# A change to a kernel

A Trainium2 kernel in raw Bass. Each change is traced through the code before it is run; then its result is given, and at the end why.

## The inputs

The reference program's inputs, by name, type and shape:

~~~text
x: float32 [8, 128, 16, 16]
L0_conv_Wq: float32 [128, 128]
L0_conv_bq: float32 [128]
L0_conv_Wk: float32 [128, 128]
L0_conv_bk: float32 [128]
L0_conv_Wv: float32 [128, 128]
L0_conv_bv: float32 [128]
L1_conv_w_in: float32 [256, 128]
L1_conv_b_in: float32 [256]
L1_conv_dw_w: float32 [224, 1, 7, 7]
L1_conv_dw_b: float32 [224]
L1_conv_pw0_w: float32 [64, 32]
L1_conv_pw0_b: float32 [64]
L1_conv_pw1_w: float32 [128, 64]
L1_conv_pw1_b: float32 [128]
L1_conv_w_out: float32 [128, 128]
L1_conv_b_out: float32 [128]
~~~

## The kernel

This version passes the check below.

~~~python
from contextlib import ExitStack
import concourse.bass as bass
from concourse import mybir
F32 = mybir.dt.float32
ALU = mybir.AluOpType
ACT = mybir.ActivationFunctionType
AX_X = mybir.AxisListType.X
C = 128
B, H, W = 8, 16, 16
HW = H * W
NTOK = B * HW
S = 4
GN = 4
K = 7
PAD = K // 2
GC = C // H
PITCH = W + PAD
ROW = 160
BW = B * W
CH = 512
NCH = NTOK // CH
IPC = CH // HW
QUAD = 4
EPS = 1e-5
POOL_CHUNKS = (0, 1)
POOL_RESIDUAL = (2, 3)
ACT_IMAGES = (3, 5, 7)
WARM = (8, 3, 6, 8, 3, 3, 6)
HEAD_QUADS = (1, 2)
ACT_QUAD = 3
COUT = 16
PW0_AFTER = 8
OFF_BLOCK = -1e30
DIMS = (C // 4, C // 2, C)
NGR = [d // GC for d in DIMS]
G0 = [0, NGR[0], NGR[0] + NGR[1]]
NG = sum(NGR)
NQ = NG // QUAD
EARLY = [("wq", C), ("wk", C), ("wv", C), ("ident", C), ("offmask", C), ("blk", GC),
         ("bq", 1), ("bk", 1), ("bv", 1), ("b_inA", 1), ("b_inB", 1), ("pw0_b", 1), ("pw1_b", 1),
         ("b_out", 1), ("eps", 1), ("dw_b", NG)]
LATE = [("w_in", 2 * C), ("pw0", DIMS[1]), ("pw1", C), ("w_out", C)]
def columns(layout):
    at, out = 0, {}
    for name, n in layout:
        out[name] = (at, at + n)
        at += n
    return out, at
E_COL, E_N = columns(EARLY)
L_COL, L_N = columns(LATE)
def build(nc, x, gavg, early, late, taps, out):
    with ExitStack() as ctx:
        def sb(name, shape):
            return ctx.enter_context(nc.sbuf_tensor(name, shape, F32))
        def sem(name):
            return ctx.enter_context(nc.semaphore(name))
        x_sb = sb("x_sb", [C, B, H, W])
        x1 = sb("x1", [C, B, H, W])
        x1n = sb("x1n", [C, B, HW])
        g_sb = sb("g_sb", [C, C])
        e_sb = sb("e_sb", [C, E_N])
        l_sb = sb("l_sb", [C, L_N])
        taps_sb = sb("taps_sb", [C, NG, K, H])
        toep = sb("toep", [C, NG, K, GC, H])
        abcA = sb("abcA", [C, H, ROW])
        abcB = sb("abcB", [C, H, ROW])
        cin = sb("cin", [C, NG, ROW])
        cout = x1n[:, :, :].rearrange("p b n -> p (b n)").rearrange("p (g n) -> p g n", n=BW)
        dw = [sb("dw0", [C, H, BW]),
              x_sb[:, :, :, :].rearrange("p b h w -> p (b h w)").rearrange("p (h n) -> p h n", h=H),
              sb("dw2", [C, H, BW])]
        staged = sb("staged", [C, 2 * IPC, H, W])
        room = [[t[:, :, :].rearrange("p h n -> p (h n)"), 0] for t in (dw[0], dw[2])]
        def tmp(*shape):
            n = 1
            for d in shape:
                n *= d
            r = next(r for r in room if r[1] + n <= NTOK)
            at, r[1] = r[1], r[1] + n
            names = "abc"[:len(shape)]
            dims = {m: d for m, d in zip(names, shape)}
            return r[0][:, at:at + n].rearrange(f"p ({' '.join(names)}) -> p {' '.join(names)}", **dims)
        st = sb("st", [C, B, 6])
        colsum = tmp(B, H, S)
        sums = tmp(2, B, H)
        pairs = tmp(len(POOL_CHUNKS) * IPC, HW // 2)
        dev = sb("dev", [C, B, 2])
        dev2 = sb("dev2", [C, B, 2])
        vpart = sb("vpart", [C, B, 2])
        std = sb("std", [C, B])
        warm = sb("warm", [C, 3])
        a1 = sb("a1", [C, B])
        b1 = sb("b1", [C, B])
        scaled = tmp(2, B, H)
        normed = tmp(2, B, H)
        q_sb = tmp(C)
        k_sb = tmp(C)
        v_sb = tmp(C)
        score = tmp(C)
        nmax = sb("nmax", [C, 1])
        probs = tmp(C)
        rsum = sb("rsum", [C, 1])
        rinv = sb("rinv", [C, 1])
        pnorm = tmp(C)
        pT = tmp(C)
        o_sb = tmp(B, H)
        mdiff = sb("mdiff", [C, B])
        msum = sb("msum", [C, B])
        m2 = sb("m2", [C, B])
        rcen = tmp(B, H)
        rsq = sb("rsq", [C, B])
        within = sb("within", [C, B])
        yrow = tmp(B, H)
        ysum = sb("ysum", [C, B])
        yd = tmp(B, H)
        yd2 = tmp(B, H)
        yq = sb("yq", [C, B])
        v2 = sb("v2", [C, B])
        std2 = sb("std2", [C, B])
        a2 = sb("a2", [C, B])
        b2 = sb("b2", [C, B])
        bank = [ctx.enter_context(nc.psum_tensor(f"bank{i}", [C, CH], F32)) for i in range(8)]
        conv_bank = [bank[4], bank[5], bank[6]]
        psM, psV = bank[6], bank[7]
        psQ, psK, psVt, psS = bank[0], bank[1], bank[2], bank[3]
        psP, psO = bank[4], bank[0]
        unread = bank[5]
        def ecol(name, rows=C):
            a, b = E_COL[name]
            return e_sb[0:rows, a:b]
        def lcol(name, rows=C):
            a, b = L_COL[name]
            return l_sb[0:rows, a:b]
        x_in = [sem(f"x_in{i}") for i in range(NCH)]
        gavg_in, early_in, late_in = sem("gavg_in"), sem("early_in"), sem("late_in")
        taps_in = [sem(f"taps_in{i}") for i in range(3)]
        pairs_done, colsum_pool = sem("pairs_done"), sem("colsum_pool")
        stats_done, mean_ps, vpart_done, var_ps = sem("stats_done"), sem("mean_ps"), sem("vpart_done"), sem("var_ps")
        std_done, std2_done = sem("std_done"), sem("std2_done")
        normed_done, qk_ps, v_ps, q_done, k_done, v_done = (
            sem("normed_done"), sem("qk_ps"), sem("v_ps"), sem("q_done"), sem("k_done"), sem("v_done"))
        score_ps, score_done, exp_done, pnorm_done = sem("score_ps"), sem("score_done"), sem("exp_done"), sem("pnorm_done")
        pT_ps, pT_done, o_ps = sem("pT_ps"), sem("pT_done"), sem("o_ps")
        ysum_done, mean2_ps, v2_done, var2_ps = sem("ysum_done"), sem("mean2_ps"), sem("v2_done"), sem("var2_ps")
        affine_done = sem("affine_done")
        x1n_dve, x1n_act = sem("x1n_dve"), sem("x1n_act")
        inA_ps, inB_ps, inA_done, inB_done = sem("inA_ps"), sem("inB_ps"), sem("inA_done"), sem("inB_done")
        toep_dve, toep_pool, toep_act = sem("toep_dve"), sem("toep_pool"), sem("toep_act")
        o_done, x1_pool, x1_biased, staged_done = sem("o_done"), sem("x1_pool"), sem("x1_biased"), sem("staged_done")
        cin_in = [sem(f"cin_in{g}") for g in range(NG)]
        conv_ps, conv_done = sem("conv_ps"), sem("conv_done")
        dw_in = [sem(f"dw_in{i}") for i in range(3)]
        h0_done, pw0_ps, h1_done, pw1_ps, h2_done, out_ps = (
            sem("h0_done"), sem("pw0_ps"), sem("h1_done"), sem("pw1_ps"), sem("h2_done"), sem("out_ps"))
        y_done = [sem("y_pool"), sem("y_dve")]
        stored = sem("stored")
        dve_step = sem("dve_step")
        pads_done = sem("pads_done")
        x1n_need = []
        for k in range(NCH):
            upto = range((k + 1) * IPC)
            x1n_need.append((len([b for b in upto if b not in ACT_IMAGES]), len([b for b in upto if b in ACT_IMAGES])))
        def inner(t):
            return t[:, :, PAD:PAD + B * PITCH].rearrange("p h (b s) -> p b h s", s=PITCH)[:, :, :, 0:W]
        def pair(t, k):
            return t[:, :, k * IPC * W:(k + 1) * IPC * W]
        def toep_ready(q):
            if q in HEAD_QUADS:
                return toep_pool, HEAD_QUADS.index(q) + 1
            if q == ACT_QUAD:
                return toep_act, 1
            return toep_dve, len([i for i in range(q + 1) if i not in HEAD_QUADS and i != ACT_QUAD])
        block = ctx.enter_context(nc.Block())
        @block.sync
        def _(sp):
            for k in range(NCH):
                sp.dma_start(x_sb[:, k * IPC:(k + 1) * IPC, :, :].rearrange("c b h w -> c b (h w)"),
                             x[k * IPC:(k + 1) * IPC].rearrange("b c h w -> c b (h w)")).then_inc(x_in[k], 16)
            sp.dma_start(e_sb[:, :], early).then_inc(early_in, 16)
            for s in range(3):
                sp.dma_start(taps_sb[:, G0[s]:G0[s] + NGR[s]], taps[:, G0[s]:G0[s] + NGR[s]]).then_inc(taps_in[s], 16)
            sp.dma_start(l_sb[:, :], late).then_inc(late_in, 16)
            sp.wait_ge(pads_done, 1)
            for s, (tile, base, ready) in enumerate(((abcA, DIMS[0], inA_done), (abcA, 2 * DIMS[0], inA_done),
                                                     (abcB, 0, inB_done))):
                sp.wait_ge(ready, NCH)
                for j in range(NGR[s]):
                    g = G0[s] + j
                    sp.dma_start(cin[:, g, :], tile[base + j:base + j + NGR[s] * (GC - 1) + 1:NGR[s], :, :]
                                 ).then_inc(cin_in[g], 16)
            for k in range(NCH):
                sp.wait_ge(y_done[k // 2], k % 2 + 1)
                sp.dma_start(out[k * IPC:(k + 1) * IPC].rearrange("b c h w -> c b (h w)"),
                             x1[:, k * IPC:(k + 1) * IPC, :, :].rearrange("c b h w -> c b (h w)")
                             ).then_inc(stored, 16)
            sp.wait_ge(stored, 16 * NCH)
        @block.gpsimd
        def _(pool):
            for k in POOL_CHUNKS:
                im = slice(k * IPC, (k + 1) * IPC)
                pool.wait_ge(x_in[k], 16)
                xs = x_sb[:, im].rearrange("p b h w -> p (b h w)").rearrange("p (n s) -> p n s", s=2)
                nc.gpsimd.tensor_tensor(pairs[:, im], xs[:, :, 0], xs[:, :, 1], ALU.add).then_inc(pairs_done, 1)
                pool.wait_ge(pairs_done, k + 1)
                ps = pairs[:, im].rearrange("p b n -> p (b n)").rearrange("p (n s) -> p n s", s=2)
                nc.gpsimd.tensor_tensor(colsum[:, im].rearrange("p b h v -> p (b h v)"), ps[:, :, 0], ps[:, :, 1],
                                        ALU.add).then_inc(colsum_pool, 1)
            nc.gpsimd.memset(abcA[:, :, :], 0.0)
            nc.gpsimd.memset(abcB[:, :, :], 0.0).then_inc(pads_done, 1)
            pool.wait_ge(early_in, 16)
            for q in HEAD_QUADS:
                if (q + 1) * QUAD > G0[1]:
                    pool.wait_ge(taps_in[1], 16)
                for c in range(GC):
                    if q == HEAD_QUADS[-1] and c == GC // 2:
                        pool.wait_ge(o_done, 1)
                        for k in POOL_RESIDUAL:
                            im = slice(k * IPC, (k + 1) * IPC)
                            nc.gpsimd.tensor_tensor(
                                x1[:, im].rearrange("p b h w -> p (b h) w"),
                                x_sb[:, im].rearrange("p b h w -> p (b h) w"),
                                o_sb[:, im].rearrange("p b h -> p (b h)").unsqueeze(2).to_broadcast(
                                    [C, IPC * H, W]), ALU.add).then_inc(x1_pool, 1)
                    last = nc.gpsimd.tensor_scalar(
                        toep[:, q * QUAD:(q + 1) * QUAD, :, c, :], taps_sb[:, q * QUAD:(q + 1) * QUAD],
                        ecol("blk")[:, c:c + 1], 1.0, ALU.mult, ALU.mult)
                last.then_inc(toep_pool, 1)
            pool.wait_ge(x1n_dve, B - len(ACT_IMAGES))
            pool.wait_ge(x1n_act, len(ACT_IMAGES))
            pool.wait_ge(x1_pool, len(POOL_RESIDUAL))
            for k in range(NCH):
                im = slice(k * IPC, (k + 1) * IPC)
                nc.gpsimd.tensor_scalar(x1[:, im], x1[:, im], ecol("b_out"), 1.0, ALU.add, ALU.mult
                                        ).then_inc(x1_biased, 1)
            for g in range(G0[2]):
                s = 0 if g < G0[1] else 1
                j = g - G0[s]
                pool.wait_ge(conv_done, g + 1)
                pool.dma_start(dw[s][j:j + NGR[s] * (GC - 1) + 1:NGR[s], :, :], cout[:, g % COUT, :]
                               ).then_inc(dw_in[s], 16)
            pool.wait_ge(x1_biased, NCH)
            for k in range(2):
                im = slice(k * IPC, (k + 1) * IPC)
                pool.wait_ge(staged_done, k + 1)
                nc.gpsimd.tensor_tensor(x1[:, im], x1[:, im], staged[:, im], ALU.add).then_inc(y_done[0], 1)
        @block.scalar
        def _(act):
            act.dma_start(g_sb[:, :], gavg).then_inc(gavg_in, 16)
            act.wait_ge(gavg_in, 16)
            nc.scalar.activation(warm[:, 0:1], g_sb[:, 0:1], ACT.Sqrt)
            act.wait_ge(early_in, 16)
            act.wait_ge(var_ps, 1)
            nc.scalar.activation(std[:, :], psV[:, 0:B], ACT.Sqrt, bias=ecol("eps")).then_inc(std_done, 1)
            nc.scalar.activation(warm[:, 1:2], g_sb[:, 0:1], ACT.Exp)
            act.wait_ge(qk_ps, 1)
            nc.scalar.activation(q_sb[:, :], psQ[:, 0:C], ACT.Identity, bias=ecol("bq")).then_inc(q_done, 1)
            act.wait_ge(v_ps, 1)
            nc.scalar.copy(v_sb[:, :], psVt[:, 0:C]).then_inc(v_done, 1)
            act.wait_ge(score_done, 1)
            nc.scalar.activation(probs[:, :], score[:, :], ACT.Exp, bias=nmax[:, :], accum_out=rsum[:, :]
                                 ).then_inc(exp_done, 1)
            nc.scalar.activation(warm[:, 2:3], g_sb[:, 0:1], ACT.Sqrt)
            act.wait_ge(taps_in[2], 16)
            for c in range(GC):
                ins = nc.scalar.activation(toep[:, ACT_QUAD * QUAD:(ACT_QUAD + 1) * QUAD, :, c, :],
                                           taps_sb[:, ACT_QUAD * QUAD:(ACT_QUAD + 1) * QUAD], ACT.Copy,
                                           scale=ecol("blk")[:, c:c + 1])
            ins.then_inc(toep_act, 1)
            act.wait_ge(var2_ps, 1)
            nc.scalar.activation(std2[:, :], psV[:, 0:B], ACT.Sqrt, bias=ecol("eps"), scale=8.0 / (GN * HW)
                                 ).then_inc(std2_done, 1)
            act.wait_ge(affine_done, 1)
            for b in ACT_IMAGES:
                if b // IPC in POOL_RESIDUAL:
                    act.wait_ge(x1_pool, len(POOL_RESIDUAL))
                nc.scalar.activation(x1n[:, b, :], x1[:, b, :, :].rearrange("p h w -> p (h w)"), ACT.Identity,
                                     bias=b2[:, b:b + 1], scale=a2[:, b:b + 1]).then_inc(x1n_act, 1)
            act.wait_ge(pads_done, 1)
            for k in range(NCH):
                act.wait_ge(inA_ps, k + 1)
                nc.scalar.activation(inner(abcA)[:, k * IPC:(k + 1) * IPC],
                                     bank[k][:, :].rearrange("p (b h w) -> p b h w", b=IPC, h=H),
                                     ACT.Identity, bias=ecol("b_inA")).then_inc(inA_done, 1)
            def send_back(g):
                j = g - G0[2]
                act.wait_ge(conv_done, g + 1)
                act.dma_start(dw[2][j:j + NGR[2] * (GC - 1) + 1:NGR[2], :, :], cout[:, g % COUT, :]
                              ).then_inc(dw_in[2], 16)
            act.wait_ge(inB_ps, NCH)
            for g in range(NG):
                if g >= COUT:
                    s = max(i for i in range(3) if G0[i] <= g - COUT)
                    act.wait_ge(dw_in[s], 16 * NGR[s])
                act.wait_ge(conv_ps, g + 1)
                nc.scalar.activation(cout[:, g % COUT, :], conv_bank[g % 3][:, 0:BW], ACT.Identity,
                                     bias=ecol("dw_b")[:, g:g + 1]).then_inc(conv_done, 1)
                if g >= G0[2]:
                    send_back(g)
            for k in range(2):
                act.wait_ge(out_ps, k + 1)
                nc.scalar.copy(staged[:, k * IPC:(k + 1) * IPC],
                               bank[4 + k][:, :].rearrange("p (h b w) -> p b h w", h=H, b=IPC)
                               ).then_inc(staged_done, 1)
        @block.vector
        def _(dve):
            steps = [0]
            def link(ins):
                steps[0] += 1
                ins.then_inc(dve_step, 1)
                dve.wait_ge(dve_step, steps[0])
            def matrices(q):
                s = max(i for i in range(3) if G0[i] <= q * QUAD)
                dve.wait_ge(taps_in[s], 16)
                for c in range(GC):
                    ins = nc.vector.tensor_scalar(
                        toep[:, q * QUAD:(q + 1) * QUAD, :, c, :], taps_sb[:, q * QUAD:(q + 1) * QUAD],
                        ecol("blk")[:, c:c + 1], None, ALU.mult)
                ins.then_inc(toep_dve, 1)
            for k in range(NCH):
                dve.wait_ge(x_in[k], 16)
                for b in range(k * IPC, (k + 1) * IPC):
                    nc.vector.bn_stats(st[:, b, :], x_sb[:, b, :, :].rearrange("p h w -> p (h w)")
                                       ).then_inc(stats_done, 1)
            def column_sums(k):
                im = slice(k * IPC, (k + 1) * IPC)
                return nc.vector.tensor_reduce(
                    colsum[:, im], x_sb[:, im].rearrange("p b h (v s) -> p b h v s", s=S), AX_X, ALU.add)
            column_sums(2)
            dve.wait_ge(stats_done, B)
            dve.wait_ge(mean_ps, 1)
            link(nc.vector.tensor_tensor(dev[:, :, :], st[:, :, 1:6:3],
                                         psM[:, 0:B].unsqueeze(2).to_broadcast([C, B, 2]), ALU.subtract))
            link(nc.vector.tensor_tensor(dev2[:, :, :], dev[:, :, :], dev[:, :, :], ALU.mult))
            nc.vector.scalar_tensor_tensor(vpart[:, :, :], st[:, :, 2:6:3], 2.0 / HW, dev2[:, :, :],
                                           ALU.mult, ALU.add).then_inc(vpart_done, 1)
            link(column_sums(3))
            dve.wait_ge(colsum_pool, len(POOL_CHUNKS))
            link(nc.vector.tensor_reduce(
                sums[:, 0, :, :], colsum[:, :, :, :].rearrange("p b (u s) v -> p (b u) v s", s=S), AX_X, ALU.add))
            dve.wait_ge(std_done, 1)
            link(nc.vector.reciprocal(a1[:, :], std[:, :]))
            nc.vector.scalar_tensor_tensor(b1[:, :], psM[:, 0:B], -1.0, a1[:, :], ALU.mult, ALU.mult)
            def normalise(half):
                link(nc.vector.tensor_tensor(scaled[:, half, :, :], sums[:, half, :, :],
                                             a1[:, :].unsqueeze(2).to_broadcast([C, B, H]), ALU.mult))
                nc.vector.scalar_tensor_tensor(normed[:, half, :, :], scaled[:, half, :, :], 1.0 / H,
                                               b1[:, :].unsqueeze(2).to_broadcast([C, B, H]),
                                               ALU.mult, ALU.add).then_inc(normed_done, 1)
            normalise(0)
            link(nc.vector.tensor_reduce(sums[:, 1, :, :], colsum[:, :, :, :], AX_X, ALU.add))
            normalise(1)
            dve.wait_ge(early_in, 16)
            link(nc.vector.tensor_tensor(mdiff[:, :], st[:, :, 1], st[:, :, 4], ALU.subtract))
            nc.vector.tensor_tensor(msum[:, :], st[:, :, 1], st[:, :, 4], ALU.add)
            nc.vector.tensor_tensor(m2[:, :], st[:, :, 2], st[:, :, 5], ALU.add)
            dve.wait_ge(qk_ps, 2)
            nc.vector.tensor_scalar(k_sb[:, :], psK[:, 0:C], ecol("bk"), None, ALU.add).then_inc(k_done, 1)
            link(nc.vector.tensor_tensor(mdiff[:, :], mdiff[:, :], mdiff[:, :], ALU.mult))
            link(nc.vector.scalar_tensor_tensor(rcen[:, :, :], msum[:, :].unsqueeze(2).to_broadcast([C, B, H]),
                                                -W / 2.0, sums[:, 1, :, :], ALU.mult, ALU.add))
            dve.wait_ge(score_ps, 1)
            link(nc.vector.scalar_tensor_tensor(score[:, :], psS[:, 0:C], float(C) ** -0.5, ecol("offmask"),
                                                ALU.mult, ALU.add))
            nc.vector.tensor_reduce(nmax[:, :], score[:, :], AX_X, ALU.max, negate=True).then_inc(score_done, 1)
            link(nc.vector.scalar_tensor_tensor(m2[:, :], mdiff[:, :], HW / 4.0, m2[:, :], ALU.mult, ALU.add))
            link(nc.vector.tensor_tensor(rcen[:, :, :], rcen[:, :, :], rcen[:, :, :], ALU.mult))
            link(nc.vector.tensor_reduce(rsq[:, :], rcen[:, :, :], AX_X, ALU.add))
            link(nc.vector.scalar_tensor_tensor(within[:, :], rsq[:, :], -1.0 / W, m2[:, :], ALU.mult, ALU.add))
            nc.vector.tensor_scalar(within[:, :], within[:, :], 0.0, None, ALU.max)
            dve.wait_ge(exp_done, 1)
            link(nc.vector.reciprocal(rinv[:, :], rsum[:, :]))
            nc.vector.tensor_scalar(pnorm[:, :], probs[:, :], rinv[:, :], None, ALU.mult).then_inc(pnorm_done, 1)
            dve.wait_ge(pT_ps, 1)
            nc.vector.tensor_copy(pT[:, :], psP[:, 0:C]).then_inc(pT_done, 1)
            dve.wait_ge(o_ps, 1)
            nc.vector.tensor_scalar(o_sb[:, :, :].rearrange("p b h -> p (b h)"), psO[:, 0:C], ecol("bv"),
                                    float(W), ALU.add, ALU.mult).then_inc(o_done, 1)
            dve.wait_ge(o_done, 1)
            link(nc.vector.scalar_tensor_tensor(yrow[:, :, :], sums[:, 1, :, :], 1.0 / W, o_sb[:, :, :],
                                                ALU.mult, ALU.add))
            nc.vector.tensor_reduce(ysum[:, :], yrow[:, :, :], AX_X, ALU.add).then_inc(ysum_done, 1)
            def residual(k):
                im = slice(k * IPC, (k + 1) * IPC)
                return nc.vector.tensor_tensor(
                    x1[:, im].rearrange("p b h w -> p (b h) w"), x_sb[:, im].rearrange("p b h w -> p (b h) w"),
                    o_sb[:, im].rearrange("p b h -> p (b h)").unsqueeze(2).to_broadcast([C, IPC * H, W]), ALU.add)
            residual(0)
            dve.wait_ge(mean2_ps, 1)
            link(nc.vector.scalar_tensor_tensor(yd[:, :, :], psM[:, 0:B].unsqueeze(2).to_broadcast([C, B, H]),
                                                -8.0 / (GN * H), yrow[:, :, :], ALU.mult, ALU.add))
            link(nc.vector.tensor_tensor(yd2[:, :, :], yd[:, :, :], yd[:, :, :], ALU.mult))
            link(nc.vector.tensor_reduce(yq[:, :], yd2[:, :, :], AX_X, ALU.add))
            nc.vector.scalar_tensor_tensor(v2[:, :], yq[:, :], float(W), within[:, :], ALU.mult, ALU.add
                                           ).then_inc(v2_done, 1)
            link(residual(1))
            dve.wait_ge(std2_done, 1)
            link(nc.vector.reciprocal(a2[:, :], std2[:, :]))
            ins = nc.vector.scalar_tensor_tensor(b2[:, :], psM[:, 0:B], -8.0 / (GN * H), a2[:, :],
                                                 ALU.mult, ALU.mult)
            ins.then_inc(affine_done, 1)
            dve.wait_ge(affine_done, 1)
            for b in range(B):
                if b == POOL_RESIDUAL[0] * IPC:
                    dve.wait_ge(x1_pool, len(POOL_RESIDUAL))
                if b not in ACT_IMAGES:
                    nc.vector.tensor_scalar(x1n[:, b, :], x1[:, b, :, :].rearrange("p h w -> p (h w)"),
                                            a2[:, b:b + 1], b2[:, b:b + 1], ALU.mult, ALU.add
                                            ).then_inc(x1n_dve, 1)
            matrices(0)
            dve.wait_ge(pads_done, 1)
            for k in range(NCH):
                dve.wait_ge(inB_ps, k + 1)
                nc.vector.tensor_scalar(inner(abcB)[:, k * IPC:(k + 1) * IPC],
                                        bank[4 + k][:, :].rearrange(
                                            "p (b h w) -> p b h w", b=IPC, h=H),
                                        ecol("b_inB"), None, ALU.add).then_inc(inB_done, 1)
            matrices(4)
            dve.wait_ge(inA_done, NCH)
            dve.wait_ge(dw_in[0], 16 * NGR[0])
            for k in range(NCH):
                at = pair(dw[0][0:DIMS[0]], k).rearrange("p h (b w) -> p b h w", w=W)
                nc.vector.tensor_tensor(at, inner(abcA)[0:DIMS[0], k * IPC:(k + 1) * IPC], at, ALU.mult
                                        ).then_inc(h0_done, 1)
            matrices(5)
            matrices(6)
            for s, ps_done, bias, done in ((1, pw0_ps, "pw0_b", h1_done), (2, pw1_ps, "pw1_b", h2_done)):
                dve.wait_ge(dw_in[s], 16 * NGR[s])
                for k in range(NCH):
                    at = pair(dw[s][0:DIMS[s]], k)
                    dve.wait_ge(ps_done, k + 1)
                    nc.vector.scalar_tensor_tensor(
                        at, bank[k][0:DIMS[s], :].rearrange("p (h n) -> p h n", h=H), ecol(bias, DIMS[s]), at,
                        ALU.add, ALU.mult).then_inc(done, 1)
            dve.wait_ge(x1_biased, NCH)
            for k in range(2, NCH):
                im = slice(k * IPC, (k + 1) * IPC)
                dve.wait_ge(out_ps, k + 1)
                nc.vector.tensor_tensor(x1[:, im], x1[:, im],
                                        bank[4 + k][:, :].rearrange("p (h b w) -> p b h w", h=H, b=IPC), ALU.add
                                        ).then_inc(y_done[1], 1)
        @block.tensor
        def _(pe):
            mm = nc.tensor.matmul
            gavg = g_sb[:, :]
            def keep_warm(n):
                for _ in range(n):
                    mm(unread[:, 0:C], gavg, gavg, start=True, stop=True)
            pe.wait_ge(gavg_in, 16)
            keep_warm(WARM[0])
            pe.wait_ge(stats_done, B)
            mm(psM[:, 0:B], gavg, st[:, :, 1], start=True, stop=False)
            mm(psM[:, 0:B], gavg, st[:, :, 4], start=False, stop=True).then_inc(mean_ps, 1)
            keep_warm(WARM[1])
            pe.wait_ge(vpart_done, 1)
            mm(psV[:, 0:B], gavg, vpart[:, :, 0], start=True, stop=False)
            mm(psV[:, 0:B], gavg, vpart[:, :, 1], start=False, stop=True).then_inc(var_ps, 1)
            keep_warm(WARM[2])
            pe.wait_ge(early_in, 16)
            pe.wait_ge(normed_done, 1)
            mm(psQ[:, 0:C], ecol("wq"), normed[:, 0, :, :], start=True, stop=True).then_inc(qk_ps, 1)
            mm(psK[:, 0:C], ecol("wk"), normed[:, 0, :, :], start=True, stop=True).then_inc(qk_ps, 1)
            pe.wait_ge(normed_done, 2)
            mm(psVt[:, 0:C], normed[:, 1, :, :], ecol("wv"), start=True, stop=True).then_inc(v_ps, 1)
            pe.wait_ge(q_done, 1)
            pe.wait_ge(k_done, 1)
            mm(psS[:, 0:C], q_sb[:, :], k_sb[:, :], start=True, stop=True).then_inc(score_ps, 1)
            keep_warm(WARM[3])
            pe.wait_ge(pnorm_done, 1)
            nc.tensor.transpose(psP[:, 0:C], pnorm[:, :], ecol("ident")).then_inc(pT_ps, 1)
            pe.wait_ge(pT_done, 1)
            pe.wait_ge(v_done, 1)
            mm(psO[:, 0:C], v_sb[:, :], pT[:, :], start=True, stop=True).then_inc(o_ps, 1)
            keep_warm(WARM[4])
            pe.wait_ge(ysum_done, 1)
            mm(psM[:, 0:B], gavg, ysum[:, :], start=True, stop=True).then_inc(mean2_ps, 1)
            keep_warm(WARM[5])
            pe.wait_ge(v2_done, 1)
            mm(psV[:, 0:B], gavg, v2[:, :], start=True, stop=True).then_inc(var2_ps, 1)
            keep_warm(WARM[6])
            pe.wait_ge(late_in, 16)
            for k in range(NCH):
                pe.wait_ge(x1n_dve, x1n_need[k][0])
                if x1n_need[k][1]:
                    pe.wait_ge(x1n_act, x1n_need[k][1])
                mm(bank[k][:, :], lcol("w_in")[:, 0:C], x1n[:, k * IPC:(k + 1) * IPC, :], start=True, stop=True
                   ).then_inc(inA_ps, 1)
            for k in range(NCH):
                mm(bank[4 + k][:, :], lcol("w_in")[:, C:2 * C], x1n[:, k * IPC:(k + 1) * IPC, :],
                   start=True, stop=True).then_inc(inB_ps, 1)
            for g in range(NG):
                pe.wait_ge(cin_in[g], 16)
                if g % QUAD == 0:
                    pe.wait_ge(*toep_ready(g // QUAD))
                if g < 3:
                    pe.wait_ge(inB_done, g + 1)
                else:
                    pe.wait_ge(conv_done, g - 2)
                for kx in range(K):
                    rows = cin[:, g, 0:ROW - ROW % PITCH].rearrange("p (b s) -> p b s", s=PITCH)
                    src = bass.AP(rows.tensor, rows.offset + kx, [rows.ap[0], [PITCH, B], [1, W]])
                    last = mm(conv_bank[g % 3][:, 0:BW], toep[:, g, kx, :, :], src,
                              start=(kx == 0), stop=(kx == K - 1))
                last.then_inc(conv_ps, 1)
                if g == PW0_AFTER:
                    for k in range(NCH):
                        pe.wait_ge(h0_done, k + 1)
                        mm(bank[k][0:DIMS[1], :], lcol("pw0", DIMS[0]), pair(dw[0], k)[0:DIMS[0]], start=True, stop=True
                           ).then_inc(pw0_ps, 1)
            for k in range(NCH):
                pe.wait_ge(h1_done, k + 1)
                mm(bank[k][:, :], lcol("pw1", DIMS[1]), pair(dw[1], k)[0:DIMS[1]], start=True, stop=True
                   ).then_inc(pw1_ps, 1)
            pe.wait_ge(conv_done, NG)
            for k in range(NCH):
                pe.wait_ge(h2_done, k + 1)
                mm(bank[4 + k][:, :], lcol("w_out"), pair(dw[2], k), start=True, stop=True).then_inc(out_ps, 1)
def kernel(**inputs):
    import numpy as np
    import concourse.bacc as bacc
    from concourse.bass_utils import run_bass_kernel_spmd
    a = {k: np.ascontiguousarray(v) for k, v in inputs.items()}
    L0 = {k[8:]: v for k, v in a.items() if k.startswith("L0_conv_")}
    L1 = {k[8:]: v for k, v in a.items() if k.startswith("L1_conv_")}
    p = np.arange(C)
    same_group = (p[:, None] // GN == p[None, :] // GN)
    same_image = (p[:, None] // H == p[None, :] // H)
    early = np.zeros((C, E_N), np.float32)
    late = np.zeros((C, L_N), np.float32)
    def put(pack, cols, name, block):
        lo, hi = cols[name]
        pack[:block.shape[0], lo:lo + block.shape[1]] = block
    gavg = np.where(same_group, np.float32(1 / 8), np.float32(0))
    put(early, E_COL, "eps", np.full((C, 1), EPS, np.float32))
    put(early, E_COL, "ident", np.eye(C, dtype=np.float32))
    put(early, E_COL, "offmask", np.where(same_image, np.float32(0), np.float32(OFF_BLOCK)))
    put(early, E_COL, "blk", (p[:, None] // H == np.arange(GC)[None, :]).astype(np.float32))
    for name, w in (("wq", L0["Wq"]), ("wk", L0["Wk"]), ("wv", L0["Wv"])):
        put(early, E_COL, name, w.T)
    for name, v in (("bq", L0["bq"]), ("bk", L0["bk"]), ("bv", L0["bv"]), ("b_inA", L1["b_in"][:C]),
                    ("b_inB", L1["b_in"][C:]), ("pw0_b", L1["pw0_b"]), ("pw1_b", L1["pw1_b"]),
                    ("b_out", L1["b_out"])):
        put(early, E_COL, name, v[:, None])
    for name, w in (("w_in", L1["w_in"]), ("pw0", L1["pw0_w"]), ("pw1", L1["pw1_w"]), ("w_out", L1["w_out"])):
        put(late, L_COL, name, w.T)
    lo = E_COL["dw_b"][0]
    for s in range(3):
        first = sum(DIMS[:s])
        per = L1["dw_b"][first:first + DIMS[s]].reshape(GC, NGR[s])
        early[:, lo + G0[s]:lo + G0[s] + NGR[s]] = np.repeat(per, H, axis=0)
    taps = np.zeros((GC, H, NG, K, H), np.float32)
    for s in range(3):
        first = sum(DIMS[:s])
        w = L1["dw_w"][first:first + DIMS[s], 0].reshape(GC, NGR[s], K, K)
        for row_out in range(H):
            for row_in in range(max(0, row_out - PAD), min(H, row_out + PAD + 1)):
                taps[:, row_in, G0[s]:G0[s] + NGR[s], :, row_out] = w[:, :, row_in - row_out + PAD, :]
    taps = taps.reshape(C, NG, K, H)
    arrays = {"x": a["x"], "gavg": gavg, "early": early, "late": late, "taps": taps}
    nc = bacc.Bacc("TRN2", target_bir_lowering=False, num_devices=1)
    args = [nc.dram_tensor(f"in_{n}", v.shape, F32, kind="ExternalInput").ap() for n, v in arrays.items()]
    out = nc.dram_tensor("out_0", (B, C, H, W), F32, kind="ExternalOutput").ap()
    build(nc, *args, out)
    r = run_bass_kernel_spmd(nc, [{f"in_{n}": v for n, v in arrays.items()}], core_ids=[0])
    return r.results[0]["out_0"]
~~~

## The check

Each version is built for the chip and then run in the instruction-level simulator with its race detector on. The run must end, and the outputs must be finite and agree with the reference within bounds. A version can fail by a data race, a semaphore race, a deadlock, NaN or inf, wrong values, a read of memory that it has not written, or a refusal by the build. The simulator fills memory that was never written with NaN and refuses most reads of bytes that still belong to an earlier tile. The race detector takes semaphore waits and drains, with what follows from them, as order. Queue order serves between TensorE's matmuls and transposes, except in the row-tile case below; on another engine it does not order a compute instruction's write after an earlier compute instruction's read, whatever the distance. It also counts as data races, when nothing orders them, two engines on one PSUM bank and 32-partition quadrant, reads included; two matmuls from different row tiles of one tiling mode into one bank and quadrant; and two Pool instructions in which different Q7 cores both read or both write the same 16 partitions, the cores being counted from each operand's start partition. A wait on an engine's compute instruction covers its earlier compute instructions. Most reads of SBUF or PSUM bytes last written under another tensor's name are refused, padding included.

## Change 1, to the kernel above

~~~diff
--- before.py
+++ after.py
@@ -27,19 +27,24 @@
 ACT_IMAGES = (3, 5, 7)
 WARM = (8, 3, 6, 8, 3, 3, 6)
 HEAD_QUADS = (1, 2)
-ACT_QUAD = 3
+ACT_QUADS = (3, 5)
 COUT = 16
 PW0_AFTER = 8
+UNITS = 2
+UB = B // UNITS
+SQUARE = PAD + (H + 2 * PAD) * PITCH
 OFF_BLOCK = -1e30
 DIMS = (C // 4, C // 2, C)
-NGR = [d // GC for d in DIMS]
+DVE_CH = 32
+OFF = (0, 0, DVE_CH)
+NGR = [(d - o) // GC for d, o in zip(DIMS, OFF)]
 G0 = [0, NGR[0], NGR[0] + NGR[1]]
 NG = sum(NGR)
 NQ = NG // QUAD
 EARLY = [("wq", C), ("wk", C), ("wv", C), ("ident", C), ("offmask", C), ("blk", GC),
          ("bq", 1), ("bk", 1), ("bv", 1), ("b_inA", 1), ("b_inB", 1), ("pw0_b", 1), ("pw1_b", 1),
          ("b_out", 1), ("eps", 1), ("dw_b", NG)]
-LATE = [("w_in", 2 * C), ("pw0", DIMS[1]), ("pw1", C), ("w_out", C)]
+LATE = [("dve_taps", K * K), ("dve_bias", 1), ("w_in", 2 * C), ("pw0", DIMS[1]), ("pw1", C), ("w_out", C)]
 def columns(layout):
     at, out = 0, {}
     for name, n in layout:
@@ -69,6 +74,11 @@
         dw = [sb("dw0", [C, H, BW]),
               x_sb[:, :, :, :].rearrange("p b h w -> p (b h w)").rearrange("p (h n) -> p h n", h=H),
               sb("dw2", [C, H, BW])]
+        abcU = sb("abcU", [DVE_CH, B, SQUARE])
+        unit = sb("unit", [C, UNITS, SQUARE])
+        acc = sb("acc", [C, UNITS, 2, H, W])
+        dwU = abcU[:, :, :].rearrange("p b n -> p (b n)")[:, 0:NTOK].rearrange(
+            "p (b h w) -> p b h w", b=B, h=H)
         staged = sb("staged", [C, 2 * IPC, H, W])
         room = [[t[:, :, :].rearrange("p h n -> p (h n)"), 0] for t in (dw[0], dw[2])]
         def tmp(*shape):
@@ -146,6 +156,10 @@
         x1n_dve, x1n_act = sem("x1n_dve"), sem("x1n_act")
         inA_ps, inB_ps, inA_done, inB_done = sem("inA_ps"), sem("inB_ps"), sem("inA_done"), sem("inB_done")
         toep_dve, toep_pool, toep_act = sem("toep_dve"), sem("toep_pool"), sem("toep_act")
+        inU_done, unit_in = sem("inU_done"), [sem(f"unit_in{u}") for u in range(UNITS)]
+        tap_step, unit_done = sem("tap_step"), sem("unit_done")
+        unit_back = [sem(f"unit_back{u}") for u in range(UNITS)]
+        moved_pool, moved_dve = sem("moved_pool"), sem("moved_dve")
         o_done, x1_pool, x1_biased, staged_done = sem("o_done"), sem("x1_pool"), sem("x1_biased"), sem("staged_done")
         cin_in = [sem(f"cin_in{g}") for g in range(NG)]
         conv_ps, conv_done = sem("conv_ps"), sem("conv_done")
@@ -167,9 +181,12 @@
         def toep_ready(q):
             if q in HEAD_QUADS:
                 return toep_pool, HEAD_QUADS.index(q) + 1
-            if q == ACT_QUAD:
-                return toep_act, 1
-            return toep_dve, len([i for i in range(q + 1) if i not in HEAD_QUADS and i != ACT_QUAD])
+            if q in ACT_QUADS:
+                return toep_act, ACT_QUADS.index(q) + 1
+            return toep_dve, len([i for i in range(q + 1) if i not in HEAD_QUADS + ACT_QUADS])
+        def move_unit(engine, k, done):
+            at = pair(dw[2][0:DVE_CH], k).rearrange("p h (b w) -> p b h w", w=W)
+            engine.tensor_copy(at, dwU[:, k * IPC:(k + 1) * IPC]).then_inc(done, 1)
         block = ctx.enter_context(nc.Block())
         @block.sync
         def _(sp):
@@ -182,12 +199,18 @@
             sp.dma_start(l_sb[:, :], late).then_inc(late_in, 16)
             sp.wait_ge(pads_done, 1)
             for s, (tile, base, ready) in enumerate(((abcA, DIMS[0], inA_done), (abcA, 2 * DIMS[0], inA_done),
-                                                     (abcB, 0, inB_done))):
+                                                     (abcB, OFF[2], inB_done))):
                 sp.wait_ge(ready, NCH)
                 for j in range(NGR[s]):
                     g = G0[s] + j
                     sp.dma_start(cin[:, g, :], tile[base + j:base + j + NGR[s] * (GC - 1) + 1:NGR[s], :, :]
                                  ).then_inc(cin_in[g], 16)
+            for u in range(UNITS):
+                sp.wait_ge(unit_in[0], 16)
+                sp.wait_ge(unit_in[1], 16)
+                sp.wait_ge(unit_done, u + 1)
+                sp.dma_start(dwU[:, u * UB:(u + 1) * UB].rearrange("p b h w -> p b (h w)"),
+                             acc[:, u, 0, :, :].rearrange("p h w -> p (h w)")).then_inc(unit_back[u], 16)
             for k in range(NCH):
                 sp.wait_ge(y_done[k // 2], k % 2 + 1)
                 sp.dma_start(out[k * IPC:(k + 1) * IPC].rearrange("b c h w -> c b (h w)"),
@@ -206,7 +229,8 @@
                 nc.gpsimd.tensor_tensor(colsum[:, im].rearrange("p b h v -> p (b h v)"), ps[:, :, 0], ps[:, :, 1],
                                         ALU.add).then_inc(colsum_pool, 1)
             nc.gpsimd.memset(abcA[:, :, :], 0.0)
-            nc.gpsimd.memset(abcB[:, :, :], 0.0).then_inc(pads_done, 1)
+            nc.gpsimd.memset(abcB[:, :, :], 0.0)
+            nc.gpsimd.memset(abcU[:, :, :], 0.0).then_inc(pads_done, 1)
             pool.wait_ge(early_in, 16)
             for q in HEAD_QUADS:
                 if (q + 1) * QUAD > G0[1]:
@@ -238,6 +262,16 @@
                 pool.wait_ge(conv_done, g + 1)
                 pool.dma_start(dw[s][j:j + NGR[s] * (GC - 1) + 1:NGR[s], :, :], cout[:, g % COUT, :]
                                ).then_inc(dw_in[s], 16)
+                if g == G0[1] - 1:
+                    pool.wait_ge(dw_in[0], 16 * NGR[0])
+                    pool.wait_ge(inA_done, NCH)
+                    for k in range(NCH):
+                        at = pair(dw[0][0:DIMS[0]], k).rearrange("p h (b w) -> p b h w", w=W)
+                        nc.gpsimd.tensor_tensor(at, inner(abcA)[0:DIMS[0], k * IPC:(k + 1) * IPC], at, ALU.mult
+                                                ).then_inc(h0_done, 1)
+            pool.wait_ge(unit_back[0], 16)
+            for k in range(NCH // UNITS):
+                move_unit(nc.gpsimd, k, moved_pool)
             pool.wait_ge(x1_biased, NCH)
             for k in range(2):
                 im = slice(k * IPC, (k + 1) * IPC)
@@ -261,11 +295,14 @@
                                  ).then_inc(exp_done, 1)
             nc.scalar.activation(warm[:, 2:3], g_sb[:, 0:1], ACT.Sqrt)
             act.wait_ge(taps_in[2], 16)
+            def matrices(q, c):
+                ins = nc.scalar.activation(toep[:, q * QUAD:(q + 1) * QUAD, :, c, :],
+                                           taps_sb[:, q * QUAD:(q + 1) * QUAD], ACT.Copy,
+                                           scale=ecol("blk")[:, c:c + 1])
+                if c == GC - 1:
+                    ins.then_inc(toep_act, 1)
             for c in range(GC):
-                ins = nc.scalar.activation(toep[:, ACT_QUAD * QUAD:(ACT_QUAD + 1) * QUAD, :, c, :],
-                                           taps_sb[:, ACT_QUAD * QUAD:(ACT_QUAD + 1) * QUAD], ACT.Copy,
-                                           scale=ecol("blk")[:, c:c + 1])
-            ins.then_inc(toep_act, 1)
+                matrices(ACT_QUADS[0], c)
             act.wait_ge(var2_ps, 1)
             nc.scalar.activation(std2[:, :], psV[:, 0:B], ACT.Sqrt, bias=ecol("eps"), scale=8.0 / (GN * HW)
                                  ).then_inc(std2_done, 1)
@@ -281,8 +318,18 @@
                 nc.scalar.activation(inner(abcA)[:, k * IPC:(k + 1) * IPC],
                                      bank[k][:, :].rearrange("p (b h w) -> p b h w", b=IPC, h=H),
                                      ACT.Identity, bias=ecol("b_inA")).then_inc(inA_done, 1)
+            for k in range(NCH):
+                act.wait_ge(inB_ps, k + 1)
+                at = abcU[:, k * IPC:(k + 1) * IPC, PAD + PAD * PITCH:PAD + (PAD + H) * PITCH]
+                nc.scalar.activation(at.rearrange("p b (h s) -> p b h s", s=PITCH)[:, :, :, 0:W],
+                                     bank[4 + k][0:DVE_CH, :].rearrange("p (b h w) -> p b h w", b=IPC, h=H),
+                                     ACT.Identity, bias=ecol("b_inB", DVE_CH)).then_inc(inU_done, 1)
+                if (k + 1) * IPC % UB == 0:
+                    u = k * IPC // UB
+                    act.wait_ge(inU_done, k + 1)
+                    act.dma_start(unit[:, u, :], abcU[:, u * UB:(u + 1) * UB, :]).then_inc(unit_in[u], 16)
             def send_back(g):
-                j = g - G0[2]
+                j = OFF[2] + g - G0[2]
                 act.wait_ge(conv_done, g + 1)
                 act.dma_start(dw[2][j:j + NGR[2] * (GC - 1) + 1:NGR[2], :, :], cout[:, g % COUT, :]
                               ).then_inc(dw_in[2], 16)
@@ -296,6 +343,8 @@
                                      bias=ecol("dw_b")[:, g:g + 1]).then_inc(conv_done, 1)
                 if g >= G0[2]:
                     send_back(g)
+                if g < GC:
+                    matrices(ACT_QUADS[1], g)
             for k in range(2):
                 act.wait_ge(out_ps, k + 1)
                 nc.scalar.copy(staged[:, k * IPC:(k + 1) * IPC],
@@ -415,22 +464,44 @@
                                             "p (b h w) -> p b h w", b=IPC, h=H),
                                         ecol("b_inB"), None, ALU.add).then_inc(inB_done, 1)
             matrices(4)
-            dve.wait_ge(inA_done, NCH)
-            dve.wait_ge(dw_in[0], 16 * NGR[0])
-            for k in range(NCH):
-                at = pair(dw[0][0:DIMS[0]], k).rearrange("p h (b w) -> p b h w", w=W)
-                nc.vector.tensor_tensor(at, inner(abcA)[0:DIMS[0], k * IPC:(k + 1) * IPC], at, ALU.mult
-                                        ).then_inc(h0_done, 1)
-            matrices(5)
-            matrices(6)
-            for s, ps_done, bias, done in ((1, pw0_ps, "pw0_b", h1_done), (2, pw1_ps, "pw1_b", h2_done)):
-                dve.wait_ge(dw_in[s], 16 * NGR[s])
-                for k in range(NCH):
-                    at = pair(dw[s][0:DIMS[s]], k)
-                    dve.wait_ge(ps_done, k + 1)
-                    nc.vector.scalar_tensor_tensor(
-                        at, bank[k][0:DIMS[s], :].rearrange("p (h n) -> p h n", h=H), ecol(bias, DIMS[s]), at,
-                        ALU.add, ALU.mult).then_inc(done, 1)
+            def convolve(u):
+                dve.wait_ge(unit_in[u], 16)
+                for n in range(K * K):
+                    at = unit[:, u, n // K * PITCH + n % K:n // K * PITCH + n % K + 1]
+                    src = bass.AP(at.tensor, at.offset, [at.ap[0], [PITCH, H], [1, W]])
+                    dst = acc[:, u, n % 2, :, :]
+                    tap = lcol("dve_taps")[:, n:n + 1]
+                    if n == 0:
+                        ins = nc.vector.tensor_scalar(dst, src, tap, lcol("dve_bias"), ALU.mult, ALU.add)
+                    elif n == 1:
+                        ins = nc.vector.tensor_scalar(dst, src, tap, None, ALU.mult)
+                    else:
+                        dve.wait_ge(tap_step, u * K * K + n - 1)
+                        ins = nc.vector.scalar_tensor_tensor(dst, src, tap, dst, ALU.mult, ALU.add)
+                    ins.then_inc(tap_step, 1)
+                dve.wait_ge(tap_step, (u + 1) * K * K)
+                nc.vector.tensor_tensor(acc[:, u, 0, :, :], acc[:, u, 0, :, :], acc[:, u, 1, :, :], ALU.add
+                                        ).then_inc(unit_done, 1)
+            def gate(k, s, ps_done, bias, done):
+                at = pair(dw[s][0:DIMS[s]], k)
+                dve.wait_ge(ps_done, k + 1)
+                nc.vector.scalar_tensor_tensor(
+                    at, bank[k][0:DIMS[s], :].rearrange("p (h n) -> p h n", h=H), ecol(bias, DIMS[s]), at,
+                    ALU.add, ALU.mult).then_inc(done, 1)
+            dve.wait_ge(late_in, 16)
+            convolve(0)
+            dve.wait_ge(dw_in[1], 16 * NGR[1])
+            for k in range(NCH):
+                gate(k, 1, pw0_ps, "pw0_b", h1_done)
+            convolve(1)
+            dve.wait_ge(unit_back[1], 16)
+            for k in range(NCH // UNITS, NCH):
+                move_unit(nc.vector, k, moved_dve)
+            dve.wait_ge(dw_in[2], 16 * NGR[2])
+            dve.wait_ge(moved_pool, NCH // UNITS)
+            dve.wait_ge(moved_dve, NCH // UNITS)
+            for k in range(NCH):
+                gate(k, 2, pw1_ps, "pw1_b", h2_done)
             dve.wait_ge(x1_biased, NCH)
             for k in range(2, NCH):
                 im = slice(k * IPC, (k + 1) * IPC)
@@ -493,6 +564,7 @@
                     pe.wait_ge(*toep_ready(g // QUAD))
                 if g < 3:
                     pe.wait_ge(inB_done, g + 1)
+                    pe.wait_ge(inU_done, g + 1)
                 else:
                     pe.wait_ge(conv_done, g - 2)
                 for kx in range(K):
@@ -544,17 +616,20 @@
         put(late, L_COL, name, w.T)
     lo = E_COL["dw_b"][0]
     for s in range(3):
-        first = sum(DIMS[:s])
-        per = L1["dw_b"][first:first + DIMS[s]].reshape(GC, NGR[s])
+        first = sum(DIMS[:s]) + OFF[s]
+        per = L1["dw_b"][first:first + NGR[s] * GC].reshape(GC, NGR[s])
         early[:, lo + G0[s]:lo + G0[s] + NGR[s]] = np.repeat(per, H, axis=0)
     taps = np.zeros((GC, H, NG, K, H), np.float32)
     for s in range(3):
-        first = sum(DIMS[:s])
-        w = L1["dw_w"][first:first + DIMS[s], 0].reshape(GC, NGR[s], K, K)
+        first = sum(DIMS[:s]) + OFF[s]
+        w = L1["dw_w"][first:first + NGR[s] * GC, 0].reshape(GC, NGR[s], K, K)
         for row_out in range(H):
             for row_in in range(max(0, row_out - PAD), min(H, row_out + PAD + 1)):
                 taps[:, row_in, G0[s]:G0[s] + NGR[s], :, row_out] = w[:, :, row_in - row_out + PAD, :]
     taps = taps.reshape(C, NG, K, H)
+    first = sum(DIMS[:2])
+    put(late, L_COL, "dve_taps", np.repeat(L1["dw_w"][first:first + DVE_CH, 0].reshape(DVE_CH, K * K), UB, axis=0))
+    put(late, L_COL, "dve_bias", np.repeat(L1["dw_b"][first:first + DVE_CH, None], UB, axis=0))
     arrays = {"x": a["x"], "gavg": gavg, "early": early, "late": late, "taps": taps}
     nc = bacc.Bacc("TRN2", target_bir_lowering=False, num_devices=1)
     args = [nc.dram_tensor(f"in_{n}", v.shape, F32, kind="ExternalInput").ap() for n, v in arrays.items()]
~~~

### Trace

1. Hunks in order.
 - Constants: `ACT_QUADS`, `UNITS`=2, `UB`=4, `SQUARE`, `DVE_CH`=32, `OFF`, `NGR`, and late columns `dve_taps`, `dve_bias`.
 - Buffers: `abcU` [32,8,SQUARE], `unit`, `acc`, and the view `dwU` over `abcU`.
 - Semaphores: `inU_done`, `unit_in`, `tap_step`, `unit_done`, `unit_back`, `moved_pool`, `moved_dve`.
 - `toep_ready` uses `ACT_QUADS`; `move_unit` copies `dwU` into `dw[2][0:32]`.
 - SP: `cin` base for s=2 becomes `OFF[2]`; two DMAs go from `acc` to `dwU`.
 - Pool: memset of `abcU`; the h0 product moves here; two unit moves.
 - ACT: matrices for quads 3 and 5; a new loop reads banks 4 to 7 into `abcU` and issues DMAs to `unit`; `send_back` uses `OFF`.
 - DVE: h0 and quads 5, 6 go; `convolve`, `gate` and moves arrive.
 - PE: `wait_ge(inU_done, g + 1)` for g < 3.
 - Host: taps and bias packing.

2. Constants. GC = 128/16 = 8. NGR = [4, 8, 12], G0 = [0, 4, 12], NG = 24, NQ = 6. For s=2 the last row is 32 + 11 + 12*7 = 127, in bounds. PITCH = 19 and SQUARE = 3 + 22*19 = 421. Quads: 0 and 4 are on DVE (counts 1, 2), 1 and 2 on Pool, 3 and 5 on ACT (counts 1, 2). All six are built.

3. Space. `abcU` takes 13472 B, `unit` 3368, `acc` 4096. Four fewer groups save 1792 in `taps_sb`, 14336 in `toep`, 2560 in `cin`. Net growth is about 2.4 KB. The large buffers come to about 204.3 KB and the small ones to about 1 KB, under the limit of about 208 KiB by about 7 KB. It fits.

4. Are the convolution addresses right? The interior of `abcU` starts at 3 + 3*19 = 60. Tap n=24 (ky=kx=3) reads from 57 + 3 = 60, the centre. The last tap, n=48, starts at 120 and ends at 120 + 285 + 15 = 420, the final element. Column gaps of 3 hold memset zeros. Partition order of the DMA is c*4 + b, matching `np.repeat(..., UB)`. The values fit.

5. Accumulators. At n=2 the wait is `tap_step` >= u*49 + 1, which covers n=0, the last writer of the same half. At n=48 it is u*49 + 47, covering n=46. The closing add waits for (u+1)*49. The DVE hazards are closed by these waits.

6. Does the return DMA clobber `abcU` too soon? `dwU` occupies flat elements 0 to 2047, reaching into image 4. SP waits `unit_in[0]` and `unit_in[1]` at 16, so both unit loads have landed; each was issued after `inU_done` 2 or 4. The bytes stay under the name `abcU`. No clash.

7. The moves into `dw[2][0:32]`. Temporaries from `v_sb` onward live in that tensor. Pool waits `unit_back[0]`, which follows `unit_done` on DVE and so its earlier reads of `o_sb`; Pool's own reads of it are covered by the `x1_pool` wait. `send_back` targets rows 32 and up, so it is disjoint. The final gate waits `moved_pool` and `moved_dve` at 2 and `dw_in[2]` at 192.

8. Could h0 on Pool hang? After g=3 Pool waits `dw_in[0]` at 64 from its own four DMAs and `inA_done` at 4, then gives four `h0_done`. PE needs these after g=8, while `conv_done` reaches 4 earlier. Slot reuse: g=16 waits `dw_in[0]` at 64, g=20 waits `dw_in[1]` at 128; Pool issues those for g up to 11 without needing g >= 16. ACT emits one quad-5 column after each of g=0..7, well before PE asks at g=20. No cycle.

9. Operands. GpSimd's new work touches SBUF only. `scalar_tensor_tensor` takes a [128,1] tap from `l_sb`, and `late_in` is waited. The ACT write is partitions 0:32 from PSUM partitions 0:32. Nothing here is refused.

10. The new ACT loop in PSUM. For each k ACT does `act.wait_ge(inB_ps, k + 1)` and reads `bank[4 + k][0:DVE_CH, :]`, that is quadrant 0 of banks 4 to 7. DVE, in unchanged lines, does `dve.wait_ge(inB_ps, k + 1)` and reads `bank[4 + k][:, :]`, all four quadrants. Are the two reads of bank 4, quadrant 0, ordered for k=0?

11. Look for an edge either way. Before its read ACT waits `pads_done`, `inA_ps` up to 4, and `inB_ps` 1; its last wait on DVE work is through `affine_done` and the x1n chain, long before DVE's `inB_done`. ACT never waits `inB_done` before or inside this loop. DVE before its read waits `pads_done` and `inB_ps`; it waits neither `inU_done` nor `inA_done` there. `inU_done` is waited by PE at g < 3 and by ACT itself for the DMA. PE's two waits order the next write to banks 4 to 6 after both reads, but leave the readers unordered against each other.

12. The same holds at k=1 and k=2. At k=3 ACT waits `inU_done` 2 after its k=1, which is its own count. So nothing separates the pair on any bank. The Trainium skill, on its PSUM page, says two different engines on one bank and quadrant collide, ScalarE read against VectorE read included, even on the same bytes. The check counts reads too.

13. Forecast. Most of the new work is closed by its waits: unit loads, tap parity, return DMAs, moves, and the h0 handover. The open fault is the pair of ACT and DVE reads of banks 4 to 7, quadrant 0, released by the same `inB_ps` increment with no edge between them. It exists on every schedule, and no earlier build refusal or hang was found. A PSUM bank conflict, reported as a data race, is expected.

Verdict before the run: it fails with a data race (chance of passing: 4 in 100).

### Result

The version failed with a data race.

~~~text
PsumBankConflict: PSUM bank conflict (core 0): Activation READ(bank4) and the earlier DVE READ(bank4) both use PSUM bank 4, partitions 0-31, and nothing orders them: the earlier instruction is DVE instruction #62 and engine Activation is only synchronized with DVE instructions through #53.
Prior Instruction I-441 : DVE TensorScalarPtr wait:S[inB_ps]>=1 out=[dt.float32@abcB_set+3:[[2560, 128], [19, 2], [160, 16], [1, 16]]] in=[dt.float32@bank4_set:[[512, 128], [1, 512]], dt.float32@e_sb_set+652:[[681, 128], [1, 1]]] op0=AluOpType.add reverse0=False op1=AluOpType.bypass reverse1=False apply_transpose=False is_tensor_scalar_addr=False is_scalar_tensor_tensor=False is_tensor_tensor_scan=False negate_second_output=False  update:S[inB_done]++1
Current Instruction I-229 : ACT Activation wait:S[inB_ps]>=1 out=[dt.float32@abcU_set+60:[[3368, 32], [421, 2], [19, 16], [1, 16]]] in=[dt.float32@bank4_set:[[512, 32], [1, 512]], dt.float32@e_sb_set+652:[[681, 32], [1, 1]], 1, 0] func=ActivationFunctionType.Identity  update:S[inU_done]++1
~~~

## Trying a fix

Steps 10 to 12 found this: I-229 on ACT and I-441 on DVE, instruction #62, both read `bank4`, partitions 0-31, after `inB_ps` reaches 1, and ACT is synchronized only through #53. ACT must wait for `inB_done`, which follows each DVE read of banks 4 to 7.

~~~diff
--- before.py
+++ after.py
@@ -320,5 +320,5 @@
                                      ACT.Identity, bias=ecol("b_inA")).then_inc(inA_done, 1)
             for k in range(NCH):
-                act.wait_ge(inB_ps, k + 1)
+                act.wait_ge(inB_done, k + 1)
                 at = abcU[:, k * IPC:(k + 1) * IPC, PAD + PAD * PITCH:PAD + (PAD + H) * PITCH]
                 nc.scalar.activation(at.rearrange("p b (h s) -> p b h s", s=PITCH)[:, :, :, 0:W],
~~~

DVE raises `inB_done` to k + 1 only after reading `bank[4 + k]`, and that read waited for `inB_ps`, so the ACT read now follows both the matmul and the DVE read on all four banks. No cycle appears: before `inB_done` DVE needs only `x1n`, `pads_done` and `inB_ps`, none of which waits for this ACT loop. What remains is a fault that the first message hid, in the Pool product, taps or moves; their waits appear complete. Chance of passing: 90 in 100.

The patched version passed the check.

The run confirms that `act.wait_ge(inB_done, k + 1)` cures the fault; the patched version was not run on a chip. It gives up the overlap of the two reads of each bank. "ACT must wait" is too strong: DVE waiting for `inU_done` before its read would order them too. The forecast's "needs only" is false: `matrices(0)` first waits for `taps_in[0]`, which SP's load raises without this loop.

## Why change 1 failed

The rule, in the message and on the Trainium skill's PSUM page, is that two engines on one bank and quadrant need order, reads included. In the kernel before the change, DVE was the only reader of the `inB` results, and ACT's `inA` loop read banks 0 to 3.

A run of the failing version on a chip could go wrong: if the reads overlap in time, the page gives `PSUM_COLLISION` and mostly wrong data (not run for this kernel).

The trace in hindsight. The trace's forecast was right, and steps 10 to 12 decided it.

Step 12 misplaces one wait: the wait for `inU_done` at 2 stands at the end of k=1, before the read at k=2, and at k=3 the wait is for 4, after that read; both are ACT's own counts, so the conclusion holds. Recounts give 2432 bytes of growth, the last tap ending at 420, `tap_step` waits of 1 and 47, and `dw_in[2]` at 192.

Reaching the simulator settles the space sum and the operand doubts for the build. The failing run stopped before it could test the return DMAs, the moves and the h0 handover. The patched version leaves those lines as they were and passed as a whole, so the check found no fault in them there.

To carry over. When a change gives a second engine a read of PSUM results that another engine already reads, check that the two reads fall in different banks or different 32-partition quadrants, or that waits, directly or through a chain, order one after the other; a shared wait on the producing matmul orders neither reader against the other.
